# A change to a kernel

A Trainium2 kernel in raw Bass. Each change is traced through the code before it is run; then its result is given, and at the end why.

## The inputs

The reference program's inputs, by name, type and shape:

~~~text
x: float32 [3125, 256]
src: int32 [53125]
dst: int32 [53125]
L0_gnn_W1: float32 [256, 1024]
L0_gnn_b1: float32 [1024]
L0_gnn_g1: float32 [1024]
L0_gnn_beta1: float32 [1024]
L0_gnn_W2: float32 [1024, 512]
L0_gnn_b2: float32 [512]
L0_gnn_g2: float32 [512]
L0_gnn_beta2: float32 [512]
L0_gnn_W3: float32 [512, 256]
L0_gnn_b3: float32 [256]
L0_gnn_g3: float32 [256]
L0_gnn_beta3: float32 [256]
L0_mix_w_qkv: float32 [768, 256, 5]
L0_mix_bn_gamma: float32 [768]
L0_mix_bn_beta: float32 [768]
L0_mix_w_dw: float32 [768, 1, 5]
L0_mix_w_pw: float32 [768, 32, 1]
L0_mix_w_res: float32 [256, 512, 1]
L0_mix_b_res: float32 [256]
L0_ffn_attention_mask: float32 [8, 1, 1, 128]
L0_ffn_wr: float32 [256, 1]
L0_ffn_br: float32 [1]
L0_ffn_w1: float32 [256, 1024]
L0_ffn_b1: float32 [1024]
L0_ffn_w2: float32 [1024, 256]
L0_ffn_b2: float32 [256]
~~~

## The kernel

This version passes the check below. Parts that the changes do not touch are left out, as marked.

~~~python
from contextlib import ExitStack
import numpy as np
import concourse.bass as bass
from concourse import mybir
F32 = mybir.dt.float32
F16 = mybir.dt.float16
BF16 = mybir.dt.bfloat16
I32 = mybir.dt.int32
ALU = mybir.AluOpType
ACT = mybir.ActivationFunctionType
AX = mybir.AxisListType.X
N = 3125
E = 53125
P = 125
T = N // P
G = 5
D = 256
D1, D2, D3 = 1024, 512, 256
CW = G * P + 1
CH = CW // 2
NC = T // G
EC = 512
ER = -(-E // EC)
EQ = 4
HALO = 40
EW = EC + 2 * HALO
# ... lines 27 to 34 stand in the diff
PADE = NWIN * HALO + 4 * HALO
HUGE = 3e38
SHIFTS = 10
ROUNDS_EQ = HALO // SHIFTS
EQW = EC + HALO
EPS = 1e-5
F16_TOP = 32000.0
X_SCALE = 2048.0
BALL = float(np.float32(1.0 - 1e-5))
RMAX = float(np.arctanh(np.float64(np.float32(1.0 - 1e-5))))
# ... lines 45 to 50 stand in the diff
CHUNKS = (3, 4, 4, 2)
ROW = D + 3
AT_ROOT, AT_MEAN, AT_W = D, D + 1, D + 2
# ... lines 54 to 62 left out
FANNED = P // 16 * 16
PARTS_OF_ROWS = ((0, FANNED), (FANNED, P))
# ... lines 65 to 82 stand in the diff
class Steps:
    def __init__(self, eng, sem):
        self.eng, self.sem, self.base, self.k = eng, sem, 0, 0
    def did(self, ins):
        ins.then_inc(self.sem, 1)
        self.k += 1
    def settle(self):
        self.eng.wait_ge(self.sem, self.base + self.k)
# ... lines 91 to 96 left out
def free(ap, offset, dims):
    return bass.AP(ap.tensor, ap.offset + offset, [list(ap.ap[0])] + [list(d) for d in dims])
# ... lines 99 to 101 left out
def _build(ctx, nc, a, out, scratch):
    counts_dram, w_dram = scratch["counts"], scratch["w"]
    def sb(name, shape, dt):
        return ctx.enter_context(nc.sbuf_tensor(name, shape, dt))
    sems = {}
    def sem(name):
        if name not in sems:
            sems[name] = ctx.enter_context(nc.semaphore(name))
        return sems[name]
    def milestone(name):
        if name in PE_MILESTONES:
            return sem("pe_milestones")
        return sem("act_milestones" if name in ACT_MILESTONES else "dve_milestones")
# ... lines 115 to 117 left out
    big = sb("big", [128, 12800], F32)
# ... lines 119 to 121 left out
    wm = sb("wm", [128, 3328], F32)
    scr = sb("scr", [128, 15328], F32)
    ident = sb("ident", [128, 128], F32)
# ... lines 125 to 131 stand in the diff
        o = at[region]
        at[region] = o + n
        assert at[region] <= t.shape[1], (region, at[region])
        return t[:, o:o + n]
    x_rows = rows[:P, :].rearrange("p (t d) -> p t d", t=T)
    x2 = rows[:P, :].bitcast(F16).rearrange("p (t h d) -> p t h d", t=T, h=2)
# ... lines 138 to 143 stand in the diff
    h2in = big[:P, :].bitcast(F16).rearrange("p (t h d) -> p t h d", t=T, h=2)
    xn2 = big[:P, 0:T * ROW].rearrange("p (t d) -> p t d", t=T)
# ... lines 146 to 155 left out
    f2 = wb[:, 0:2048].rearrange("p (k n) -> p k n", k=8)
    f1s = wa[:, :].bitcast(F16).rearrange("p (c h n) -> p c h n", c=4, h=2)
# ... lines 158 to 163 stand in the diff
    g3r, be3r = wm[:P, 1792:2048], wm[:P, 2048:2304]
    fb2r, wrr = wm[:P, 2304:2560], wm[:P, 2560:2816]
    fb2r_slots = wm[:SL, 2304:2560]
    sT = take("scr", NT * CW).rearrange("p (m c) -> p m c", m=NT)
    veps = take("scr", CW)
    tdiv = take("scr", CW)
# ... lines 170 to 175 stand in the diff
    chosen = gram[:, 1, :].rearrange("p (h n) -> p h n", h=2)
    wdp, wdt, wds = (acc[:ER, s * EW:(s + 1) * EW] for s in range(3))
    at_edges = at["scr"]
    esrc_i = take("scr", EW)[:ER].bitcast(I32)
    edst_i = take("scr", EW)[:ER].bitcast(I32)
    esrc = take("scr", EW)[:ER]
    ekey = take("scr", EW)[:ER]
    edp = take("scr", EW)[:ER]
    edt = take("scr", EW)[:ER]
    wkey = take("scr", EW)[:ER]
    fwd = take("scr", EC)[:ER]
    bwd = take("scr", EC)[:ER]
# ... lines 188 to 190 left out
    evalue = late.bitcast(F16)
# ... lines 192 to 195 left out
    alike = [scr[:ER, s * SHIFTS * EQW // 2:(s + 1) * SHIFTS * EQW // 2].bitcast(F16).rearrange(
# ... lines 197 to 241 left out
    for _, k in SEARCH:
# ... lines 243 to 262 left out
    def c_(n):
        return take("col", n)
# ... lines 265 to 273 left out
    bng, bnb, bns, bnt, wdw, tmp6 = (c_(NT) for _ in range(6))
    zcol = c_(2)
# ... lines 276 to 280 left out
    ss1 = c_(4)
    bound = c_(8)
# ... lines 283 to 288 stand in the diff
    g_scale, g_back, hid_back, out_back = (c_(1) for _ in range(4))
    ocol, oroot = c_(G)[:P], c_(G)[:P]
    n4, f4 = (col[:P, T * n:T * n + T] for n in (1, 2))
    flagf, flagi = c_(1), c_(1).bitcast(I32)
# ... lines 293 to 316 left out
    xpoly, z_scale, z_shift = wv, y_scale, y_back
    wpieces = [(wa[:, c * 512:(c + 1) * 512], w1s[:, c]) for c in range(4)]
# ... lines 319 to 324 stand in the diff
        return psum[:, 5:7, 0:4 * P]
    def pair(i, p=128):
# ... lines 327 to 334 left out
    def turned_home(c, n, hx, j=None):
# ... lines 336 to 344 left out
    edt16 = acc[:ER, o + T:o + T + EC // 2].bitcast(BF16)
    edp16 = acc[:ER, (T - G) * D + CW + 3 * P:(T - G) * D + CW + 3 * P + EC // 2].bitcast(BF16)
    wtemp = [acc[:, o + T:o + T + 256].bitcast(F16),
             acc[:, (T - G) * D + CW + 3 * P:(T - G) * D + CW + 3 * P + 256].bitcast(F16)]
    umax_row = [acc[0:1, o:o + CW] for o in ((T - G) * D, (T - 2 * G) * D)]
    def quarter(j, width):
# ... lines 351 to 367 stand in the diff
        if c < W1_PIECES:
            return spare[:, 128 + 256 * (c - 2):384 + 256 * (c - 2)].bitcast(F16)
# ... lines 370 to 377 left out
    def _(sp):
        def load(dst, src, name):
            sp.dma_start(dst, src).then_inc(sem(name), 16)
        def load_rows(dst, src, name):
            for lo, hi in PARTS_OF_ROWS:
                sp.dma_start(dst[lo:hi], src[lo:hi]).then_inc(sem(name), 16)
# ... lines 384 to 408 left out
        far = sp.value_load(flagi[0:1, 0:1], min_val=0, max_val=1)
# ... lines 410 to 490 left out
    def _(pool):
        done = Steps(pool, sem("pool_steps"))
# ... lines 493 to 498 left out
        pool.memset(wp[:, :, :], 0.0).then_inc(sem("blocks_cleared"), 1)
# ... lines 500 to 503 left out
        pool.affine_select(out=ident[:, :], in_=ident[:, :], compare_op=ALU.not_equal, fill=1.0, base=0,
                           pattern=[[-1, 128]], channel_multiplier=1).then_inc(sem("ident_ready"), 1)
        pool.wait_ge(sem("ident_ready"), 1)
# ... lines 507 to 509 left out
        pool.iota(iop_all[:P].bitcast(BF16), pattern=[[1, P], [0, 2]], base=0, channel_multiplier=0,
                  allow_small_or_imprecise_dtypes=True).then_inc(sem("ident_ready"), 1)
        pool.iota(tiles25, pattern=[[1, T]], base=0, channel_multiplier=0,
                  allow_small_or_imprecise_dtypes=True).then_inc(sem("iota_ready"), 1)
        pool.iota(group_of, pattern=[[0, 1]], base=0, channel_multiplier=1,
                  allow_small_or_imprecise_dtypes=True).then_inc(sem("iota_ready"), 1)
# ... lines 516 to 525 stand in the diff
        cells = counts_dram.rearrange("t p (n o) -> (t p n) o", o=1)
        def landing(n):
# ... lines 528 to 595 left out
        done.did(dve.scalar_tensor_tensor(out=key, in0=esrc, scalar=float(N), in1=edp,
                                          op0=ALU.mult, op1=ALU.add))
        done.settle()
        done.did(dve.scalar_tensor_tensor(out=key, in0=est, scalar=float(P * (N - 1)), in1=key,
                                          op0=ALU.mult, op1=ALU.add))
        done.did(dve.scalar_tensor_tensor(out=edp, in0=edt, scalar=-float(P), in1=edp, op0=ALU.mult, op1=ALU.add))
# ... lines 602 to 612 left out
    def _(dve):
        done = Steps(dve, sem("dve_steps"))
        def layernorm_stats(src, width, n, t):
            parts = max(1, width // 512)
# ... lines 617 to 681 left out
        def half_batch(b):
            ohp, oht = onehot[HOME[b]]
            if HOME_FREE[b]:
                dve.wait_ge(sem("degree_used"), HOME_FREE[b])
            done.did(dve.tensor_tensor(ohp, free(edp16, b * DB, [[2, DB // 2], [0, P], [1, 2]]),
                                       free(iop, 0, [[0, DB // 2], [2, P], [1, 2]]), ALU.is_equal))
            dve.tensor_tensor(oht, free(edt16, b * DB, [[2, DB // 2], [0, TW], [1, 2]]),
                              free(iop, 0, [[0, DB // 2], [2, TW], [1, 2]]), ALU.is_equal).then_inc(
                sem("onehot_done"), 1)
        dve.wait_ge(sem("edges_loaded"), 32)
        edge_keys(dve, done, ekey, esrc, edp, edt, wkey)
# ... lines 693 to 743 stand in the diff
            done.did(dve.tensor_tensor(gw[:, k, 0:512], bank(2 * k, 128, 512), wq[:, k, 0:512], ALU.mult))
# ... lines 745 to 756 stand in the diff
        done.settle()
        dve.wait_ge(milestone("bnroot_done"), AFTER["bnroot_done"])
        done.did(dve.reciprocal(tmp6, tmp6))
        done.settle()
        done.did(dve.tensor_tensor(bns, tmp6, bng, ALU.mult))
# ... lines 762 to 773 stand in the diff
        self_ = free(esrc, HALO, [[1, EC]])
# ... lines 775 to 781 stand in the diff
                    fs = sem("far_steps")
                    per = KEY_STEPS + 3 * (EC // EB)
# ... lines 784 to 787 left out
                    into = fwd if side == 0 else bwd
# ... lines 789 to 796 left out
        done.did(dve.scalar_tensor_tensor(out=bwd, in0=bwd, scalar=2.0e7, in1=free(ekey, HALO, [[1, EC]]),
                                          op0=ALU.mult, op1=ALU.add))
        done.settle()
        dve.tensor_scalar(bwd, bwd, 2.0e7, None, ALU.min).then_inc(milestone("index_ready"), 1)
# ... lines 801 to 807 stand in the diff
        dve.wait_ge(sem("iota_ready"), 2)
        dve.wait_ge(sem("ident_ready"), 2)
# ... lines 810 to 815 left out
        dve.tensor_scalar(reach, tiles25[:ER], least_tile, group_of, ALU.is_ge, ALU.mult).then_inc(
            milestone("reach_ready"), 1)
        dve.wait_ge(milestone("reach_turned"), AFTER["reach_turned"])
        dve.tensor_reduce(needed, bank(6, T, ER), AX, ALU.max).then_inc(milestone("needed_ready"), 1)
        done.did(dve.tensor_reduce(quarters, free(ident[:, :], 0, [[1, T], [TW, 4]]), AX, ALU.add))
# ... lines 821 to 826 stand in the diff
        def all_degrees():
            dve.wait_ge(sem("degree_used"), sum(DEGREE_RUNS))
# ... lines 829 to 892 left out
        def quotients(c, n):
            sides = []
            for k in (n, n + 1):
                src, half = part_of(c, k)
# ... lines 897 to 910 left out
        def key(c, n):
            src, half = part_of(c, n)
# ... lines 913 to 915 left out
        def weigh(c, n):
            src, half = part_of(c, n)
# ... lines 918 to 1032 left out
        def step1(t, b, b4, loaded, before=2):
# ... lines 1034 to 1207 left out
        done.did(dve.scalar_tensor_tensor(out=fits, in0=earlier[:, 1, :], scalar=wanted, in1=masks[:, 1, :],
                                          op0=ALU.is_lt, op1=ALU.mult))
        done.did(dve.scalar_tensor_tensor(out=slot, in0=earlier[:, 1, :], scalar=wanted, in1=earlier[:, 0, :],
                                          op0=ALU.min, op1=ALU.add))
# ... lines 1212 to 1214 left out
        done.did(dve.scalar_tensor_tensor(out=slot, in0=slot, scalar=float(SL * FAR), in1=chosen_now,
                                          op0=ALU.subtract, op1=ALU.mult))
# ... lines 1217 to 1221 left out
        done.did(dve.scalar_tensor_tensor(out=row_of, in0=tile_of, scalar=-float(SL), in1=slot, op0=ALU.mult,
                                          op1=ALU.add))
# ... lines 1224 to 1231 left out
        for lo, hi in ((0, 7), (7, PAIRS)):
# ... lines 1233 to 1282 left out
    def _(act):
        done = Steps(act, sem("act_steps"))
        act.wait_ge(sem("ident_ready"), 1)
        act.copy(ident16[:, :], ident[:, :]).then_inc(milestone("ident16_ready"), 1)
        act.preload_act_table(ACT.Sqrt)
        act.wait_ge(sem("eps_ready"), 4)
        def ground_roots(n, lo, hi):
            act.wait_ge(milestone(f"xvar_done{n}"), AFTER[f"xvar_done{n}"])
            act.activation(rstd[:, lo:hi], ca[:, lo:hi], ACT.Sqrt).then_inc(milestone(f"xroot_done{n}"), 1)
            act.wait_ge(milestone(f"ratio2_done{n}"), AFTER[f"ratio2_done{n}"])
            act.activation(cb[:, lo:hi], cb[:, lo:hi], ACT.Sqrt, scale=float(D)).then_inc(
# ... lines 1294 to 1296 left out
        def z_rows(c):
            for t in range(c * G, c * G + G):
# ... lines 1299 to 1310 stand in the diff
        z_rows(0)
        z_rows(1)
        turned_z(0)
# ... lines 1314 to 1329 stand in the diff
        squares = [(wa[:, c * 512:(c + 1) * 512], 512, None, ss1[:, c:c + 1]) for c in range(4)]
        for L, (w, nk, width, g) in enumerate(((w2, 8, D2, g1c), (w3, 4, D3, g2c))):
# ... lines 1332 to 1334 left out
        def weight_squares(lo, hi):
# ... lines 1336 to 1338 left out
            for w, width, g, into in squares[lo:hi]:
                done.settle()
                done.did(act.activation(junk[:, 0:width], w, ACT.Square, scale=1.0 if g is None else g,
                                        accum_out=into))
            if hi == len(squares):
                done.settle()
                act.activation(ssb[:, 0:8], be1c, ACT.Square).then_inc(sem("squares_done"), 1)
                act.activation(ssb[:, 8:12], be2c, ACT.Square).then_inc(sem("squares_done"), 1)
        def scale_roots():
# ... lines 1348 to 1350 left out
            act.activation(bound[:, 0:6], bank(5, 128, 6, 16), ACT.Sqrt).then_inc(milestone("bounds_read"), 1)
# ... lines 1352 to 1392 left out
        def spread(c, m):
            act.wait_ge(sem("s_done"), c * NT + (m + 1))
            act.activation(halves(sTs[c % 2][:, m, :]), pair(m % 2), ACT.Relu if m < 4 else ACT.Copy).then_inc(
                sem("s_evac"), 1)
            square(pair(m % 2), c, NT + m)
        def out_square(c, n):
            act.wait_ge(sem("o_done"), c * 4 + (n + 1))
            src, half = (hTs[c % 2], n) if n < 2 else (sTs[c % 2], n - 2)
# ... lines 1401 to 1404 left out
        def out_keep(c):
            act.wait_ge(sem("out_summed"), c + 1)
            act.copy(outs_kept, bank(4, 128, 3 * P)).then_inc(sem("out_kept"), 1)
        def out_root(c):
            act.wait_ge(sem("out_turned"), c + 1)
            act.activation(oroot, bank(4, P, G, 432), ACT.Sqrt, scale=1.0 / RMAX ** 2).then_inc(sem("out_rooted"), 1)
        def mixed_norms(c):
            for j in range(G):
# ... lines 1413 to 1415 left out
                act.activation(sqjunk, accv[:, t, :], ACT.Square, accum_out=n4[:, t:t + 1]).then_inc(
                    sem("n4_done"), 1)
        def veps_made(c):
            act.wait_ge(sem("norm_spread"), c + 1)
            act.wait_ge(sem("qk_done"), 4 * c)
            act.activation(halves(veps), pair(0), ACT.Relu, scale=1.0 / RMAX ** 2, bias=minus_one).then_inc(
                sem("u_done"), 1)
            act.wait_ge(sem("u_done"), c + 1)
            act.activation(veps, veps, ACT.Sqrt, scale=1e-30, bias=tiny).then_inc(sem("veps_done"), 1)
            act.activation(halves(umax_row[c % 2]), pair(0, 1), ACT.Relu, scale=1.0 / RMAX ** 2,
# ... lines 1426 to 1435 stand in the diff
            if (c, at) == (2, 3):
                pieces_high(0, W1_PIECES)
# ... lines 1438 to 1489 left out
        def turn_in(t, k_tiles, g, be, layer):
            act.wait_ge(sem(f"trx{layer}_done"), t + 1)
            act.wait_ge(sem(f"h{layer}_done"), t)
            for k in range(k_tiles):
                last = act.activation(xT[:, k, :], bank(5 + k // 4, 128, P, (k % 4) * P), ACT.Identity,
                                      scale=g[:, k:k + 1], bias=be[:, k:k + 1])
# ... lines 1496 to 1499 left out
        def high(t, width, tile, layer):
# ... lines 1501 to 1526 left out
        def step1(t, b, before=2):
# ... lines 1528 to 1548 left out
        def ffn_norms():
            act.wait_ge(sem("ffnw_loaded"), 32)
            for n in range(4):
                w = (wa, wb)[n // 2]
                done.did(act.activation(fjunk, w[:, n % 2 * 1024:(n % 2 + 1) * 1024], ACT.Square,
                                        accum_out=ssf[:, n:n + 1]))
# ... lines 1555 to 1576 left out
        step2(T, 1, last=True)
# ... lines 1578 to 1587 left out
        def base_row(t, upto):
# ... lines 1589 to 1595 left out
            act.activation(accv[:, t, :], pre[1][:, 0:D], ACT.Identity,
                           scale=one_more, bias=mean_part).then_inc(sem("sum_done"), 1)
        def router_sum(t):
            act.wait_ge(sem("wprod_done"), t + 1)
            act.activation(pre[1][:, D:2 * D], pre[1][:, D:2 * D], ACT.Identity,
                           accum_out=xn2[:, t, AT_W:AT_W + 1]).then_inc(sem("w_done"), 1)
# ... lines 1602 to 1624 left out
        def high_part(q):
# ... lines 1626 to 1629 left out
            act.activation(gT16[:, q % GR, 0, 0:width], gtemp[q % GR][:, 0:width], ACT.Identity,
                           scale=g_scale).then_inc(sem("ghigh_done"), 1)
        for c, tiles in enumerate(CHUNKS):
            for m in range(8):
# ... lines 1634 to 1637 left out
                act.activation(gtemp[q % GR][:, 0:tiles * SL], inner(q), ACT.Gelu_apprx_tanh,
                               scale=hid_back, bias=fb1c[:, m:m + 1]).then_inc(sem("gelu_done"), 1)
# ... lines 1640 to 1647 left out
    def _(pe):
        def mm(o, l, r, start, stop):
            return pe.matmul(o, l, r, start=start, stop=stop)
# ... lines 1651 to 1657 stand in the diff
                mm(bank(6, ER, EC), ident16[:ER, 0:ER], alike[r % 2][:, k, HALO:HALO + EC], first, final)
                last = mm(bank(7, ER, EC), ident16[:ER, 0:ER], alike[r % 2][:, k, behind:behind + EC], first, final)
            if hi == SHIFTS:
                last.then_inc(sem("alike_used"), 1)
        def turn_edges(name, b, tile):
            pe.wait_ge(milestone(f"{name}_ready"), AFTER[f"{name}_ready"])
            for g in range(EQ):
                last = pe.transpose(bank(b, 128, ER, g * ER), tile[:, g * 128:(g + 1) * 128], ident[:ER, 0:ER])
            last.then_inc(milestone(f"{name}_turned"), 1)
        def turn_reach():
            pe.wait_ge(milestone("reach_ready"), AFTER["reach_ready"])
            pe.transpose(bank(6, T, ER), reach, ident[:ER, 0:ER]).then_inc(milestone("reach_turned"), 1)
        def turn_needed():
            pe.wait_ge(milestone("needed_ready"), AFTER["needed_ready"])
            pe.transpose(bank(6, 1, T, 128), needed, ident[:T, 0:T]).then_inc(milestone("needed_turned"), 1)
        def degree(b):
            ohp, oht = onehot[HOME[b]]
            pe.wait_ge(sem("onehot_done"), b + 1)
            if b == DEGREE_RUNS[0]:
                pe.wait_ge(sem("ft_done"), G)
            for j in range(DB):
                last = mm(psum[TW * (j % 4):TW * (j % 4) + TW, 5, 0:P], oht[:, j // 2, :, j % 2],
                          ohp[:, j // 2, :, j % 2], b in (0, DEGREE_RUNS[0]) and j < 4,
# ... lines 1681 to 1697 stand in the diff
                pe.wait_ge(sem("z_done"), t + 1)
                mm(bank(0, 128, D + 1), zv[:, t, 0:128], zv[:, t, :], t == 0, False)
                last = mm(bank(0, 128, 129, LOWER), zv[:, t, 128:256], zv[:, t, 128:257], False, t == T - 1)
            return last
# ... lines 1702 to 1728 stand in the diff
                for k in range(2):
                    last = mm(bank(b, 128, n1 - n0, o), gram[:, k, m * 128:(m + 1) * 128], wq[:, k, n0:n1],
# ... lines 1731 to 1754 stand in the diff
            pe.wait_ge(sem("ft_done"), (NC - 1) * G)
# ... lines 1756 to 1758 left out
        def degrees_and_bounds():
            pe.wait_ge(sem("degree_kept"), 2)
            pe.wait_ge(milestone("squares_summed"), AFTER["squares_summed"])
            mm(bank(5, 128, 7, 16), ones[:, :], sums7, True, True).then_inc(milestone("bounds_done"), 1)
            mm(bank(5, P, T, 256), degree4, quarters, True, True).then_inc(milestone("degree_summed"), 1)
# ... lines 1764 to 1774 left out
        def norm_spread(c):
            pe.wait_ge(sem("norm_kept"), c + 1)
            pe.wait_ge(sem("s_evac"), c * NT + NT)
            pe.wait_ge(sem("sq_done"), c * 12 + 12)
            if c == 0:
                pe.wait_ge(sem("chosen_ready"), 4)
# ... lines 1781 to 1783 left out
        def hidden(c, m):
            if m >= 2:
                pe.wait_ge(sem("h_done"), c * NT + (m - 1))
            elif c >= 1:
                pe.wait_ge(sem("row_kept"), c)
                pe.wait_ge(sem("s_evac"), c * NT + (m - 1))
                pe.wait_ge(sem("sq_done"), c * 12 + (m - 1))
# ... lines 1791 to 1800 stand in the diff
        def spread(c, lo=0, hi=NT):
            hT = hTs[c % 2]
            for m in range(lo, hi):
                if m < 2:
                    pe.wait_ge(sem("h_done"), c * NT + (m + 5))
                else:
                    pe.wait_ge(sem("s_evac"), c * NT + (m - 1))
                    pe.wait_ge(sem("sq_done"), c * 12 + (NT + m - 1))
                pe.wait_ge(sem("h_done"), c * NT + (m + 1))
                for h in range(2):
                    last = mm(bank(2 * (m % 2) + h, 128, CH), wp[:, m, :], hT[:, m, h * CH:(h + 1) * CH], True, True)
                last.then_inc(sem("s_done"), 1)
                if m % 2 == 1:
                    norm_pair(c, 2 + m // 2)
        def part_of(c, n):
            return (hTs[c % 2], n) if n < 2 else (sTs[c % 2], n - 2)
        def key_sums(c, n):
            src, half = part_of(c, n)
# ... lines 1819 to 1827 left out
        def res(c, j):
            for n in range(4):
                src, half = part_of(c, n)
# ... lines 1831 to 1833 left out
        def outs(c):
# ... lines 1835 to 1837 left out
            for n in range(4):
                src, half = part_of(c, n)
# ... lines 1840 to 1850 left out
        def outs_rest(c):
            for j in range(AHEAD[c], G):
                if j == 4 and c == 0:
                    pe.wait_ge(sem("degree_kept"), 1)
                if j == 4 and c == 1:
                    pe.wait_ge(milestone("dinv_read"), AFTER["dinv_read"])
                    pe.wait_ge(milestone("bounds_read"), AFTER["bounds_read"])
# ... lines 1858 to 1868 left out
        def degrees(c, at):
            for b in range(*HALF_BATCHES[c][at]) if c < len(HALF_BATCHES) else ():
                degree(b)
# ... lines 1872 to 1891 stand in the diff
                outs(c - 1)
            if c == 2:
                degrees_and_bounds()
# ... lines 1895 to 1901 stand in the diff
            degrees(c, 0)
# ... lines 1903 to 1928 left out
        def aggregate(layer, t, k, b, parts, visit, free_sem, free_at, between=()):
# ... lines 1930 to 1984 left out
        def product2(t, lo=0, hi=8):
# ... lines 1986 to 1996 left out
        def step1(t, k, i, before=2):
# ... lines 1998 to 2142 left out
        "wdw": tiles(v["L0_mix_w_dw"][order, 0, 2]), "wpw": np.ascontiguousarray(wpw),
# ... lines 2144 to 2160 left out
~~~

## The check

Each version is built for the chip and then run in the instruction-level simulator with its race detector on. The run must end, and the outputs must be finite and agree with the reference within bounds. A version can fail by a data race, a semaphore race, a deadlock, NaN or inf, wrong values, a read of memory that it has not written, or a refusal by the build. The simulator fills memory that was never written with NaN and refuses most reads of bytes that still belong to an earlier tile.

## Change 1, to the kernel above

~~~diff
--- before.py
+++ after.py
@@ -27,8 +27,8 @@
 NWIN = -(-E // HALO)
 EB = 32
 DB = 16
-EARLY = 11
-DEGREE_RUNS = (22, 10)
+EARLY = 2
+DEGREE_RUNS = (18, 14)
 ROWS_A_GROUP = 4
 GROUPS = ER // ROWS_A_GROUP
 IN_GROUP = EQ * ROWS_A_GROUP
@@ -45,6 +45,7 @@
 ROUND = 1.5 * 2 ** 23
 NT = 6
 NORMED = 256.0
+Z_SCALE = 1024.0
 GR = 4
 KSEL = N // 2 - 1
 SL = 122
@@ -65,18 +66,18 @@
 ROWS_IN = 16 * len(PARTS_OF_ROWS)
 ACT_MILESTONES = (
     "ident16_ready", "xroot_done0", "norm_done0", "log_done0", "xroot_done1", "norm_done1", "log_done1", "zcol_done",
-    "zrow_done", "bnroot_done", "value_kept", "bounds_read",
+    "zrow_done", "wqroot_done", "bnroot_done", "value_kept", "bounds_read",
     "droot_done", "n4root_done", "tanh_done", "fnorm_done",
 )
 DVE_MILESTONES = (
     "xvar_done0", "ratio2_done0", "ratio_done0", "zscale_ready0", "xvar_done1", "ratio2_done1", "ratio_done1",
-    "zscale_ready1", "flag_part", "flag_ready", "gram_copied",
-    "wp_done", "bnvar_done", "bn_done", "index_ready", "value_ready", "edges_ready", "reach_ready", "needed_ready",
+    "zscale_ready1", "gram_copied",
+    "wqscale_done", "bnvar_done", "bn_done", "flag_part", "flag_ready", "index_ready", "value_ready", "edges_ready", "reach_ready", "needed_ready",
     "needs_ready", "squares_summed", "dinv_read", "scales_ready", "be2w_read", "n4_ready", "f4_ready", "fscale_done",
     "router_done",
 )
 PE_MILESTONES = (
-    "flag_sum", "zsum_done", "zcol_spread", "gram_turned", "gw_done", "bnsum_done", "index_turned",
+    "zsum_done", "zcol_spread", "wq_summed", "gram_turned", "gw_done", "wq_read", "bnsum_done", "flag_sum", "index_turned",
     "value_turned", "reach_turned", "needed_turned", "bounds_done", "degree_summed", "be2w_done", "fsum_done",
 )
 AFTER = {name: n + 1 for names in (ACT_MILESTONES, DVE_MILESTONES, PE_MILESTONES) for n, name in enumerate(names)}
@@ -125,7 +126,7 @@
     ones = sb("ones", [128, 128], F32)
     ident16 = sb("ident16", [128, 128], F16)
     kones = sb("kones", [128, 128], F32)
-    col = sb("col", [128, 855], F32)
+    col = sb("col", [128, 859], F32)
     at = {"scr": 0, "col": 0, "wm": 0, "big": 0}
     def take(region, n):
         t = {"scr": scr, "col": col, "wm": wm, "big": big}[region]
@@ -138,6 +139,7 @@
     accv = acc[:P, 0:T * D].rearrange("p (t d) -> p t d", t=T)
     zv = acc[:P, :].rearrange("p (t d) -> p t d", t=T)
     zT = take("big", 2 * NC * CW).rearrange("p (k c) -> p k c", k=2)
+    z16 = big[:, 0:2 * NC * CW].bitcast(F16).rearrange("p (k h c) -> p k h c", k=2, h=2)
     hT0 = take("big", NT * CW).rearrange("p (m c) -> p m c", m=NT)
     sq3 = take("big", 3 * CW).rearrange("p (m c) -> p m c", m=3)
     tdiv2 = take("big", CW)
@@ -158,6 +160,7 @@
     f2s = wb[:, 0:2048].bitcast(F16).rearrange("p (c h n) -> p c h n", c=4, h=2)
     zi = wb[:P, 0:3072].bitcast(F16)
     wq = take("wm", 2 * 768).rearrange("p (k n) -> p k n", k=2)
+    wq16 = wm[:, 0:2 * 768].bitcast(F16).rearrange("p (k h n) -> p k h n", k=2, h=2)
     wp = take("wm", NT * 128).rearrange("p (m n) -> p m n", m=NT)
     wres = take("wm", 4 * D).rearrange("p (k n) -> p k n", k=4)
     b1r, b2r, b3r = wm[:P, 0:1024], wm[:P, 1024:1536], wm[:P, 1536:1792]
@@ -170,6 +173,8 @@
     spare = take("scr", 3 * D)
     degree4, junk = spare[:, 0:P], spare[:, 128:128 + 512]
     sq = [sq3[:, m, :] for m in range(3)] + [take("scr", CW)]
+    wq_high = scr[:, at["scr"] - 882:at["scr"] - 882 + 768].bitcast(F16).rearrange("p (k n) -> p k n", k=2)
+    assert at["scr"] - 882 == SHIFTS * EQW
     gram = take("scr", 512).rearrange("p (k n) -> p k n", k=2)
     bresr = take("scr", 256)[:P]
     sqjunk = gram[:P, 0, :]
@@ -283,6 +288,7 @@
     w1_scale, w1_back, gw2_scale, gw2_back = (c_(1) for _ in range(4))
     y_scale, y_back, h2_scale = (c_(T)[:P] for _ in range(3))
     eps_x = c_(1)
+    ssq, wq_scale, wq_back = c_(2), c_(1), c_(1)
     minus_one, tiny = c_(1), c_(1)
     ssf, fnorm = c_(5), c_(3)
     f_scale, f_back = c_(2), c_(2)
@@ -319,6 +325,12 @@
     wpieces += [(wb[:, c * 512:(c + 1) * 512], w2s[:, c]) for c in range(8)]
     def bank(b, p, n, o=0):
         return psum[:p, b, o:o + n]
+    def z_parts(c, h):
+        b = 2 + c % 2 * 3
+        third = 4 if c % 2 == 0 else 1
+        parts = [(z16[:, k, h, c * CW:c * CW + 4 * P], bank(b + k, 128, 4 * P)) for k in range(2)]
+        return parts + [(z16[:, :, h, c * CW + 4 * P:c * CW + 5 * P],
+                         bank(third, 128, 2 * P).rearrange("p (k q) -> p k q", k=2))]
     def turned(b, n):
         return psum[:, b, :].bitcast(F16)[:, 0:n * (P + 1)].rearrange("p (n q) -> p n q", n=n)[:, :, 0:P]
     def turned_halves():
@@ -351,17 +363,18 @@
         return psum[32 * j:32 * j + 32, 4, 0:width]
     def res_bank(j):
         return bank(j if j < 4 else 5, P, D)
-    HOME = [b % 3 if b < 21 else (b - 21) % 2 for b in range(sum(DEGREE_RUNS))]
+    HOME = [b % 3 if b < DEGREE_RUNS[0] else (b - DEGREE_RUNS[0]) % 2 for b in range(sum(DEGREE_RUNS))]
     HOME_FREE = [max([p + 1 for p in range(b) if HOME[p] == HOME[b]], default=0) for b in range(len(HOME))]
-    HALF_BATCHES = (((11, 12), (12, 12), (12, 14), (14, 17), (17, 20), (20, 22)),
-                    ((22, 23), (23, 23), (23, 25), (25, 28), (28, 30), (30, 32)))
+    HALF_BATCHES = (((2, 3), (3, 3), (3, 6), (6, 10), (10, 14), (14, 18)),
+                    ((18, 20), (20, 20), (20, 23), (23, 27), (27, 30), (30, 32)))
     PIECES_AT = {(3, 5): (0, 4)}
     ROWS_AT = {(3, 5): (0, 12)}
     W1_PIECES = 4
     ROW_BUFFERS = 4 * NC
     def row_buffer(t):
         c, k, n = t % ROW_BUFFERS // 4, t % 4 // 2, t % 2
-        return zT[:P, k, c * CW + n * D:c * CW + (n + 1) * D]
+        o = k * NC * CW + n * (NC * CW // 2) + c * CH
+        return big[:P, o:o + D]
     def piece_buffer(c):
         if c < 2:
             return wtemp[c]
@@ -516,10 +529,23 @@
         pool.wait_ge(sem("ident_ready"), 2)
         done.did(pool.memset(zv[:, :, D:D + 1], 1.0))
         done.settle()
-        pool.memset(free(zT, P * G, [[NC * CW, 2], [CW, NC], [1, 1]]), 0.0).then_inc(sem("ident_ready"), 1)
+        pool.memset(free(z16, P * G, [[NC * CW, 4], [CW, NC], [1, 1]]), 0.0).then_inc(sem("ident_ready"), 1)
         pool.wait_ge(sem("ident_ready"), 3)
         pool.wait_ge(sem("zi_ready"), 1)
         pool.tensor_copy(zi[:, (T - 1) * P:T * P], ident[:P, 0:P]).then_inc(sem("zi_ready"), 1)
+        pool.wait_ge(sem("mixw_loaded"), 16 * 10)
+        for m in range(NT):
+            pool.tensor_scalar(wp[:, m, :], wp[:, m, :], wdw[:, m:m + 1], None, ALU.mult).then_inc(sem("wp_scaled"), 1)
+        pool.wait_ge(milestone("xvar_done0"), AFTER["xvar_done0"])
+        pool.wait_ge(milestone("zsum_done"), AFTER["zsum_done"])
+        pool.tensor_copy(edp16, free(edp, HALO, [[1, EC]])).then_inc(sem("dst16_ready"), 1)
+        pool.tensor_copy(edt16, free(edt, HALO, [[1, EC]])).then_inc(sem("dst16_ready"), 1)
+        pool.wait_ge(milestone("gw_done"), AFTER["gw_done"])
+        done.did(pool.memset(chosen, 0.0))
+        done.settle()
+        for j in range(4):
+            pool.memset(chosen[32 * j:32 * j + 1, j % 2, :], 1.0).then_inc(sem("chosen_ready"), 1)
+            pool.wait_ge(sem("chosen_ready"), j + 1)
         pool.wait_ge(sem("counts_cleared"), ROWS_IN * T)
         pool.wait_ge(milestone("edges_ready"), AFTER["edges_ready"])
         pool.wait_ge(milestone("value_kept"), AFTER["value_kept"])
@@ -693,51 +719,39 @@
         for n, (lo, hi) in enumerate(GROUND):
             row_statistics(lo, hi)
             ground_scale(n, lo, hi)
-        dstf = wkey
-        done.did(dve.tensor_copy(dstf, edst_i))
-        done.settle()
-        mid, nxt, far_ = (free(dstf, HALO + s, [[1, EC]]) for s in (0, 1, HALO))
-        done.did(dve.tensor_tensor(fwd, mid, nxt, ALU.is_gt))
-        done.did(dve.tensor_tensor(bwd, mid, far_, ALU.is_equal))
-        done.settle()
-        done.did(dve.scalar_tensor_tensor(out=bwd, in0=mid, scalar=float(N), in1=bwd, op0=ALU.is_lt, op1=ALU.mult))
-        done.settle()
-        done.did(dve.tensor_tensor(fwd, fwd, bwd, ALU.max))
-        done.settle()
-        dve.tensor_reduce(flagf[:ER], fwd, AX, ALU.max).then_inc(milestone("flag_part"), 1)
-        dve.wait_ge(milestone("flag_sum"), AFTER["flag_sum"])
-        done.did(dve.tensor_scalar(flagf[0:1], bank(7, 1, 1), 1.0, None, ALU.min))
-        done.settle()
-        dve.tensor_copy(flagi[0:1, 0:1], flagf[0:1]).then_inc(milestone("flag_ready"), 1)
-        dve.wait_ge(milestone("flag_ready"), AFTER["flag_ready"])
-        far = dve.value_load(flagi[0:1, 0:1], min_val=0, max_val=1)
-        def equality(r):
+        def z_low(c):
+            for n, ((into, src), (high, _)) in enumerate(zip(z_parts(c, 1), z_parts(c, 0))):
+                dve.wait_ge(sem("zT_done"), 3 * c + n + 1)
+                dve.scalar_tensor_tensor(out=into, in0=src, scalar=Z_SCALE, in1=high, op0=ALU.mult,
+                                         op1=ALU.subtract).then_inc(sem("zlow_done"), 1)
+        def equality(r, lo=0, hi=SHIFTS):
             if r >= 2:
                 dve.wait_ge(sem("alike_used"), r - 1)
-            dve.tensor_tensor(alike[r % 2], free(ekey, 0, [[0, SHIFTS], [1, EQW]]),
-                              free(ekey, 1 + r * SHIFTS, [[1, SHIFTS], [1, EQW]]), ALU.is_equal).then_inc(
-                sem("alike_ready"), 1)
-        done.settle()
-        equality(0)
-        equality(1)
-        dve.wait_ge(milestone("zsum_done"), AFTER["zsum_done"])
-        done.did(dve.tensor_copy(edp16, free(edp, HALO, [[1, EC]])))
-        done.did(dve.tensor_copy(edt16, free(edt, HALO, [[1, EC]])))
-        done.settle()
-        half_batch(0)
+            dve.tensor_tensor(alike[r % 2][:, lo:hi, :], free(ekey, 0, [[0, hi - lo], [1, EQW]]),
+                              free(ekey, 1 + r * SHIFTS + lo, [[1, hi - lo], [1, EQW]]), ALU.is_equal).then_inc(
+                sem("alike_ready"), hi - lo)
+        done.settle()
+        z_low(0)
+        z_low(1)
+        equality(0, 0, 5)
+        z_low(2)
+        equality(0, 5, 10)
+        z_low(3)
+        equality(1, 0, 5)
+        z_low(4)
+        equality(1, 5, 10)
         dve.wait_ge(milestone("zrow_done"), AFTER["zrow_done"])
         done.did(dve.scalar_tensor_tensor(out=gram[:, 0, :], in0=zspread, scalar=nzcol[:, 0:1], in1=bank(0, 128, D),
                                           op0=ALU.mult, op1=ALU.add))
         dve.scalar_tensor_tensor(out=gram[:, 1, 128:256], in0=zspread[:, 128:256], scalar=nzcol[:, 1:2],
                                  in1=bank(0, 128, 128, LOWER), op0=ALU.mult, op1=ALU.add).then_inc(milestone("gram_copied"), 1)
+        dve.wait_ge(milestone("wqroot_done"), AFTER["wqroot_done"])
+        done.did(dve.tensor_scalar(wq_back, wq_back, 1e-20, 1.0 / F16_TOP, ALU.max, ALU.mult))
+        done.settle()
+        dve.reciprocal(wq_scale, wq_back).then_inc(milestone("wqscale_done"), 1)
         dve.wait_ge(milestone("gram_turned"), AFTER["gram_turned"])
         dve.tensor_copy(gram[:, 1, 0:128], bank(4, 128, 128)).then_inc(sem("gram_whole"), 1)
-        half_batch(1)
-        dve.wait_ge(sem("mixw_loaded"), 16 * 10)
-        for m in range(NT):
-            last = dve.tensor_scalar(wp[:, m, :], wp[:, m, :], wdw[:, m:m + 1], None, ALU.mult)
-        last.then_inc(milestone("wp_done"), 1)
-        half_batch(2)
+        equality(2)
         dve.wait_ge(milestone("gram_copied"), AFTER["gram_copied"])
         dve.wait_ge(milestone("gw_done"), AFTER["gw_done"])
         for k in range(2):
@@ -745,12 +759,12 @@
             done.did(dve.tensor_tensor(gw[:, k, 512:768], bank(1, 128, 256, 256 * k), wq[:, k, 512:768], ALU.mult))
         done.settle()
         dve.tensor_tensor(gw[:, 0, :], gw[:, 0, :], gw[:, 1, :], ALU.add).then_inc(sem("wgw_done"), 1)
-        half_batch(3)
-        done.did(dve.memset(chosen, 0.0))
-        done.settle()
-        for j in range(4):
-            dve.memset(chosen[32 * j:32 * j + 1, j % 2, :], 1.0).then_inc(sem("chosen_ready"), 1)
-        half_batch(4)
+        dve.wait_ge(sem("wgw_done"), 1)
+        dve.wait_ge(milestone("wq_read"), AFTER["wq_read"])
+        for k in range(2):
+            dve.wait_ge(sem("wq_high"), k + 1)
+            dve.scalar_tensor_tensor(out=wq16[:, k, 0, :], in0=wq[:, k, :], scalar=wq_scale, in1=wq_high[:, k, :],
+                                     op0=ALU.mult, op1=ALU.subtract).then_inc(sem("wq_low"), 1)
         dve.wait_ge(milestone("bnsum_done"), AFTER["bnsum_done"])
         dve.tensor_scalar(tmp6, bank(3, 128, NT), 1.0 / N, None, ALU.mult).then_inc(milestone("bnvar_done"), 1)
         done.did(dve.tensor_scalar(bnt, bank(3, 128, NT, 16), 1.0 / N, None, ALU.mult))
@@ -762,12 +776,28 @@
         done.settle()
         done.did(dve.tensor_tensor(bnt, bnt, bns, ALU.mult))
         done.settle()
+        done.did(dve.tensor_scalar(bns, bns, wq_back, 1.0 / Z_SCALE, ALU.mult, ALU.mult))
+        done.settle()
         dve.tensor_tensor(bnt, bnb, bnt, ALU.subtract).then_inc(milestone("bn_done"), 1)
-        equality(2)
-        half_batch(5)
         equality(3)
-        for b in range(6, EARLY - 1):
-            half_batch(b)
+        dstf = wkey
+        done.did(dve.tensor_copy(dstf, edst_i))
+        done.settle()
+        mid, nxt, far_ = (free(dstf, HALO + s, [[1, EC]]) for s in (0, 1, HALO))
+        done.did(dve.tensor_tensor(fwd, mid, nxt, ALU.is_gt))
+        done.did(dve.tensor_tensor(bwd, mid, far_, ALU.is_equal))
+        done.settle()
+        done.did(dve.scalar_tensor_tensor(out=bwd, in0=mid, scalar=float(N), in1=bwd, op0=ALU.is_lt, op1=ALU.mult))
+        done.settle()
+        done.did(dve.tensor_tensor(fwd, fwd, bwd, ALU.max))
+        done.settle()
+        dve.tensor_reduce(flagf[:ER], fwd, AX, ALU.max).then_inc(milestone("flag_part"), 1)
+        dve.wait_ge(milestone("flag_sum"), AFTER["flag_sum"])
+        done.did(dve.tensor_scalar(flagf[0:1], bank(5, 1, 1, 400), 1.0, None, ALU.min))
+        done.settle()
+        dve.tensor_copy(flagi[0:1, 0:1], flagf[0:1]).then_inc(milestone("flag_ready"), 1)
+        dve.wait_ge(milestone("flag_ready"), AFTER["flag_ready"])
+        far = dve.value_load(flagi[0:1, 0:1], min_val=0, max_val=1)
         dve.wait_ge(sem("alike_used"), ROUNDS_EQ)
         done.did(dve.tensor_copy(bwd, bank(7, ER, EC)))
         done.did(dve.tensor_copy(fwd, bank(6, ER, EC)))
@@ -775,7 +805,6 @@
         done.did(dve.tensor_tensor(self_, free(dstf, HALO, [[1, EC]]), self_, ALU.is_equal))
         done.settle()
         with dve.If(far > 0):
-            dve.wait_ge(sem("degree_used"), EARLY - 1)
             dve.memset(sqjunk[:, 0:1], 0.0).then_inc(sem("window_used"), 1)
             with dve.Fori(1, NWIN) as w:
                 for side in (0, 1):
@@ -801,7 +830,8 @@
         dve.scalar_tensor_tensor(out=fwd, in0=fwd, scalar=1.0, in1=self_, op0=ALU.add, op1=ALU.add).then_inc(
             milestone("value_ready"), 1)
         done.did(dve.tensor_reduce(least_tile, free(edt, HALO, [[1, EC]]), AX, ALU.min))
-        half_batch(EARLY - 1)
+        dve.wait_ge(sem("dst16_ready"), 2)
+        half_batch(0)
         dve.wait_ge(milestone("index_turned"), AFTER["index_turned"])
         at_r = free(bank(6, 128, EQ * ER), 0, [[1, ER], [ER, EQ]])
         dve.tensor_copy(eidx[:, :].rearrange("p (r g) -> p r g", g=EQ), at_r).then_inc(milestone("edges_ready"), 1)
@@ -821,6 +851,7 @@
         dve.wait_ge(milestone("needed_turned"), AFTER["needed_turned"])
         dve.tensor_scalar(needs[0:1, :], bank(6, 1, T, 128), 1.0, None, ALU.max).then_inc(milestone("needs_ready"), 1)
         done.settle()
+        half_batch(1)
         def first_degrees():
             dve.wait_ge(sem("degree_used"), DEGREE_RUNS[0])
             dve.tensor_copy(degree4, bank(5, 128, P)).then_inc(sem("degree_kept"), 1)
@@ -1299,12 +1330,9 @@
                 act.activation(zv[:, t, 0:D], x_rows[:, t, :], ACT.Identity, scale=z_scale[:, t:t + 1],
                                bias=z_shift[:, t:t + 1]).then_inc(sem("z_done"), 1)
         def turned_z(c):
-            for k in range(2):
-                act.wait_ge(sem("trz_done"), 3 * c + k + 1)
-                act.copy(zT[:, k, c * CW:c * CW + 4 * P], bank(2 + k, 128, 4 * P)).then_inc(sem("zT_done"), 1)
-            act.wait_ge(sem("trz_done"), 3 * c + 3)
-            act.copy(zT[:, :, c * CW + 4 * P:c * CW + 5 * P],
-                     bank(4, 128, 2 * P).rearrange("p (k q) -> p k q", k=2)).then_inc(sem("zT_done"), 1)
+            for n, (into, src) in enumerate(z_parts(c, 0)):
+                act.wait_ge(sem("trz_done"), 3 * c + n + 1)
+                act.activation(into, src, ACT.Copy, scale=Z_SCALE).then_inc(sem("zT_done"), 1)
         ground_roots(0, *GROUND[0])
         act.wait_ge(sem("ident_ready"), 3)
         act.wait_ge(milestone("zscale_ready0"), AFTER["zscale_ready0"])
@@ -1314,16 +1342,30 @@
         act.preload_act_table(ACT.Sqrt)
         ground_roots(1, *GROUND[1])
         act.wait_ge(milestone("zscale_ready1"), AFTER["zscale_ready1"])
+        z_rows(2)
+        turned_z(1)
+        z_rows(3)
+        z_rows(4)
         for c in range(2, NC):
-            z_rows(c)
-        for c in range(1, NC):
             turned_z(c)
+        act.wait_ge(sem("mixw_loaded"), 16 * 10)
+        for k in range(2):
+            act.activation(wq_high[:, k, :], wq[:, k, :], ACT.Square, accum_out=ssq[:, k:k + 1]).then_inc(
+                sem("wq_squared"), 1)
         act.wait_ge(milestone("zsum_done"), AFTER["zsum_done"])
         done.did(act.copy(zcol, free(bank(0, 128, 1, D), 0, [[LOWER + 128 - D, 2]])))
         done.settle()
         act.activation(nzcol, zcol, ACT.Copy, scale=-1.0 / N).then_inc(milestone("zcol_done"), 1)
         act.wait_ge(milestone("zcol_spread"), AFTER["zcol_spread"])
         act.copy(zspread, bank(1, 128, D)).then_inc(milestone("zrow_done"), 1)
+        act.wait_ge(milestone("wq_summed"), AFTER["wq_summed"])
+        act.activation(wq_back, bank(5, 128, 1, 410), ACT.Sqrt).then_inc(milestone("wqroot_done"), 1)
+        act.wait_ge(milestone("wqscale_done"), AFTER["wqscale_done"])
+        for k in range(2):
+            act.activation(wq_high[:, k, :], wq[:, k, :], ACT.Copy, scale=wq_scale).then_inc(sem("wq_high"), 1)
+        for k in range(2):
+            act.wait_ge(sem("wq_low"), k + 1)
+            act.copy(wq16[:, k, 1, :], wq_high[:, k, :]).then_inc(sem("wq_ready"), 1)
         act.wait_ge(milestone("bnvar_done"), AFTER["bnvar_done"])
         act.activation(tmp6, tmp6, ACT.Sqrt, bias=eps).then_inc(milestone("bnroot_done"), 1)
         act.wait_ge(milestone("bn_done"), AFTER["bn_done"])
@@ -1426,10 +1468,11 @@
                            bias=minus_one[0:1]).then_inc(sem("row_kept"), 1)
         for m in range(NT):
             spread(0, m)
+            if m == 1:
+                act.wait_ge(milestone("value_turned"), AFTER["value_turned"])
+                act.copy(evalue, bank(7, 128, EQ * ER)).then_inc(milestone("value_kept"), 1)
         norm_keep(0)
         veps_made(0)
-        act.wait_ge(milestone("value_turned"), AFTER["value_turned"])
-        act.copy(evalue, bank(7, 128, EQ * ER)).then_inc(milestone("value_kept"), 1)
         def besides(c, at):
             if c == 2 and at == 0:
                 scale_roots()
@@ -1651,7 +1694,7 @@
         pe.wait_ge(sem("ident_ready"), 3)
         pe.wait_ge(milestone("ident16_ready"), AFTER["ident16_ready"])
         def count_alike(r, lo=0, hi=SHIFTS):
-            pe.wait_ge(sem("alike_ready"), r + 1)
+            pe.wait_ge(sem("alike_ready"), r * SHIFTS + hi)
             for k in range(lo, hi):
                 first, final = r + k == 0, r * SHIFTS + k == HALO - 1
                 behind = HALO - 1 - r * SHIFTS - k
@@ -1681,17 +1724,20 @@
                           b in (DEGREE_RUNS[0] - 1, sum(DEGREE_RUNS) - 1) and j >= DB - 4)
             last.then_inc(sem("degree_used"), 1)
         def turn_z(c):
+            b = 2 + c % 2 * 3
             for k in range(2):
                 pe.wait_ge(sem("z_done"), G * c + 4)
-                pe.wait_ge(sem("zT_done"), 3 * c - 3 + k + 1 if c else 0)
+                if c >= 2:
+                    pe.wait_ge(sem("zlow_done"), 3 * c - 6 + k + 1)
                 for j in range(4):
-                    last = pe.transpose(bank(2 + k, 128, P, j * P), zv[:, G * c + j, k * 128:(k + 1) * 128],
+                    last = pe.transpose(bank(b + k, 128, P, j * P), zv[:, G * c + j, k * 128:(k + 1) * 128],
                                         ident[:P, 0:P])
                 last.then_inc(sem("trz_done"), 1)
             pe.wait_ge(sem("z_done"), G * c + 5)
-            pe.wait_ge(sem("zT_done"), 3 * c)
+            if c >= 2:
+                pe.wait_ge(sem("zlow_done"), 3 * c - 3)
             for k in range(2):
-                last = pe.transpose(bank(4, 128, P, k * P), zv[:, G * c + 4, k * 128:(k + 1) * 128], ident[:P, 0:P])
+                last = pe.transpose(bank(4 if c % 2 == 0 else 1, 128, P, k * P), zv[:, G * c + 4, k * 128:(k + 1) * 128], ident[:P, 0:P])
             last.then_inc(sem("trz_done"), 1)
         def gram_rows(lo, hi):
             for t in range(lo, hi):
@@ -1702,27 +1748,27 @@
         turn_z(0)
         gram_rows(0, 8)
         turn_z(1)
-        gram_rows(8, 12)
+        gram_rows(8, 14)
         turn_z(2)
-        gram_rows(12, 14)
-        pe.wait_ge(milestone("flag_part"), AFTER["flag_part"])
-        mm(bank(7, 1, 1), ones[:ER, 0:1], flagf[:ER], True, True).then_inc(milestone("flag_sum"), 1)
         gram_rows(14, 16)
         turn_z(3)
         gram_rows(16, 20)
         turn_z(4)
         gram_rows(20, T).then_inc(milestone("zsum_done"), 1)
-        pe.wait_ge(milestone("flag_ready"), AFTER["flag_ready"])
+        pe.wait_ge(sem("zlow_done"), 12)
         count_alike(0, 0, 3)
         pe.wait_ge(milestone("zcol_done"), AFTER["zcol_done"])
         for k in range(2):
             last = mm(bank(1, 128, 128, k * 128), free(zcol[:, k:k + 1], 0, [[0, 128]]), ident[:, :], True, True)
         last.then_inc(milestone("zcol_spread"), 1)
-        count_alike(0, 3, 6)
-        count_alike(0, 6, SHIFTS)
+        pe.wait_ge(sem("wq_squared"), 2)
+        for k in range(2):
+            last = mm(bank(5, 128, 1, 410), ones[:, :], ssq[:, k:k + 1], k == 0, k == 1)
+        last.then_inc(milestone("wq_summed"), 1)
+        count_alike(0, 3, SHIFTS)
         pe.wait_ge(milestone("gram_copied"), AFTER["gram_copied"])
         pe.wait_ge(sem("mixw_loaded"), 16 * 10)
-        pe.wait_ge(sem("zT_done"), 3 * NC)
+        pe.wait_ge(sem("zlow_done"), 3 * NC)
         pe.transpose(bank(4, 128, 128), gram[:, 0, 128:256], ident[:, :]).then_inc(milestone("gram_turned"), 1)
         def weigh_gram_halves(m):
             for n0, n1, b, o in ((0, 512, 2 * m, 0), (512, 768, 1, m * 256)):
@@ -1731,24 +1777,23 @@
                               k == 0, k == 1)
             return last
         weigh_gram_halves(1)
-        degree(0)
         pe.wait_ge(sem("gram_whole"), 1)
         weigh_gram_halves(0).then_inc(milestone("gw_done"), 1)
-        degree(1)
         for m in range(NT):
             for k in range(2):
-                mm(bank(3, 128, 1, 16 + m), wq[:, k, m * 128:(m + 1) * 128], zcol[:, k:k + 1], k == 0, k == 1)
-        degree(2)
+                last = mm(bank(3, 128, 1, 16 + m), wq[:, k, m * 128:(m + 1) * 128], zcol[:, k:k + 1], k == 0, k == 1)
+        last.then_inc(milestone("wq_read"), 1)
+        count_alike(1, 0, 5)
         pe.wait_ge(sem("wgw_done"), 1)
         for m in range(NT):
             last = mm(bank(3, 128, 1, m), gw[:, 0, m * 128:(m + 1) * 128], ones[:, 0:1], True, True)
         last.then_inc(milestone("bnsum_done"), 1)
-        count_alike(1)
-        degree(3)
-        degree(4)
+        count_alike(1, 5, SHIFTS)
+        count_alike(2)
         pe.wait_ge(milestone("bn_done"), AFTER["bn_done"])
-        pe.wait_ge(milestone("wp_done"), AFTER["wp_done"])
-        pe.wait_ge(sem("zT_done"), 3 * NC)
+        pe.wait_ge(sem("wq_ready"), 2)
+        pe.wait_ge(sem("wp_scaled"), NT)
+        pe.wait_ge(sem("zlow_done"), 3 * NC)
         def bias_product():
             pe.wait_ge(sem("layerw_loaded"), 48)
             pe.wait_ge(sem("cols_loaded"), 80)
@@ -1791,10 +1836,11 @@
                 if c >= 2:
                     pe.wait_ge(sem("ft_done"), (c - 2) * G + 2 * m + 2)
             for k in range(2):
-                for h in range(2):
-                    o = c * CW + h * CH
-                    last = mm(bank(2 * (m % 2) + h, 128, CH), wq[:, k, m * 128:(m + 1) * 128],
-                              zT[:, k, o:o + CH], k == 0, k == 1)
+                for hx, hw in ((0, 0), (1, 0), (0, 1)):
+                    for h in range(2):
+                        o = c * CW + h * CH
+                        last = mm(bank(2 * (m % 2) + h, 128, CH), wq16[:, k, 1 - hw, m * 128:(m + 1) * 128],
+                                  z16[:, k, hx, o:o + CH], k == 0 and (hx, hw) == (0, 0), k == 1 and (hx, hw) == (0, 1))
             last.then_inc(sem("qkv_done"), 1)
             if m in (3, 5):
                 norm_pair(c, m // 2 - 1)
@@ -1872,20 +1918,19 @@
         for m in range(NT):
             hidden(0, m)
             if m == 2:
-                count_alike(2)
-            if m == 4:
-                degree(5)
-        count_alike(3)
-        for b in range(6, EARLY - 1):
-            degree(b)
-        spread(0)
+                count_alike(3)
+                pe.wait_ge(milestone("flag_part"), AFTER["flag_part"])
+                mm(bank(5, 1, 1, 400), ones[:ER, 0:1], flagf[:ER], True, True).then_inc(milestone("flag_sum"), 1)
+        spread(0, 0, 2)
+        turn_edges("index", 6, bwd)
+        turn_edges("value", 7, fwd)
+        spread(0, 2, 4)
+        turn_reach()
+        spread(0, 4, NT)
         norm_pair(0, 5)
         norm_spread(0)
-        turn_edges("index", 6, bwd)
-        turn_edges("value", 7, fwd)
-        turn_reach()
         turn_needed()
-        BETWEEN = {(0, 5): HALF_BATCHES[0][2], (1, 1): (23, 25), (1, 2): (25, 26), (1, 3): (26, 27), (1, 4): (27, 28)}
+        BETWEEN = {(0, 5): HALF_BATCHES[0][2], (1, 1): (20, 22), (1, 2): (22, 23), (1, 3): (23, 25), (1, 4): (25, 27)}
         for c in range(NC):
             key_sums(c, 0)
             if c >= 1:
@@ -1895,7 +1940,8 @@
             if c >= 1:
                 outs_turned(c - 1)
             if c == 0:
-                degree(EARLY - 1)
+                for b in range(EARLY):
+                    degree(b)
             key_sums(c, 1)
             if c >= 1:
                 outs_rest(c - 1)
~~~

### Trace

1. Hunks in order.
   - Constants: `EARLY` 11→2, `DEGREE_RUNS` (18, 14), `Z_SCALE`; the three milestone lists; `col` 855→859.
   - Views: `z16` over `zT`, `wq16` over `wq`, `wq_high` in `scr`; new columns `ssq`, `wq_scale`, `wq_back`; `z_parts` banks 2,3,4 / 5,6,1.
   - `HOME`, `HALF_BATCHES` and `row_buffer`.
   - Pool: pad memset on `z16`, `wp` scaling, `edp16`/`edt16`, `chosen`.
   - DVE: `z_low`, split `equality`, `wq_scale`, low half of `wq`, `bns` rescale, flag block moved to bank 5, half batches later.
   - ACT: `turned_z`, `wq` squares, high half, `value_kept` earlier.
   - PE: alternating z banks, `wq_summed`, `wq_read`, fp16 products in `hidden`, turns between spreads, `BETWEEN`.

2. Milestone order. DVE now issues `gram_copied`, `wqscale_done`, `bnvar_done`, `bn_done`, `flag_part`, `flag_ready`, `index_ready`, `value_ready`: the list's order. ACT issues `zcol_done`, `zrow_done`, `wqroot_done`, `bnroot_done`, `value_kept`. PE issues `zsum_done`, `zcol_spread`, `wq_summed`, `gram_turned`, `gw_done`, `wq_read`, `bnsum_done`, `flag_sum`, `index_turned`. All three agree with their tuples, and each semaphore has one incrementing engine.

3. Space and aliasing. The new columns take 2+1+1 = 4, matching 859. In `scr`, `sT` 3756 + `veps` 626 + `tdiv` 626 + `spare` 768 + `sq[3]` 626 = 6402; 6402−882 = 5520 = 10·552, so the assert holds. `wq_high` is 5520..6288, `alike` ends at 5520, and `gram` starts at 6402. It shares words with `sq[3]` (5776..6402) and the end of `junk` (5136..5648). Can `sq[3]` be written too soon? The hidden products follow `pe.wait_ge(sem("wq_ready"), 2)`, which follows the last read of `wq_high`; closed. `junk` is written by later ACT work, after the same copies and after `wq_low`.

4. z banks. PE writes for c=0 banks 2,3,4; c=1 banks 5,6,1; c=2 returns to 2,3,4 with waits `zlow_done` ≥ 1, 2, then 3. Those are `z_low(0)`'s three increments, and each `z_low` first waits `zT_done` 3c+n+1, so both readers are finished and ACT and DVE never read one part together. For c=4 the waits are 7, 8, 9 = `z_low(2)`. The Trainium skill warns that two engines in one bank × quadrant collide even read against read; the waits cover that.
   Bank 6 for counting and bank 1 for `zcol_spread` follow `zlow_done` 12, the end of c=3. `gram_turned` (bank 4) and the weighing into bank 2 follow 15.

5. Does the z order block? ACT: rows 0,1, turn 0, rows 2, turn 1, rows 3,4, turns 2..4. PE: `turn_z(1)` needs `z_done` 10, `gram_rows(8, 14)` needs 14, `turn_z(2)` needs 15 and `z_low(0)`. DVE reaches `z_low(0)` after the ground scales; `z_low(1)` needs `zT_done` 6, obtained after rows 2. `turn_z(3)` needs `zlow_done` 4, 5, 6, from `z_low(1)`. No cycle.

6. `z16` layout. Words 0..6260 hold k,h blocks of 3130 fp16. The pad memset strides 3130 four times and 626 five times from 625: every pad column. Moving operands start at c·626 or c·626+313, a 2-byte multiple, which is legal for fp16. `row_buffer` uses k·3130 + n·1565 + c·313, 256 words inside the 313 of chunk c, so freeing still follows chunks.

7. Splitting `wq` in place. `wq16[:, k, 0, :]` writes byte 2n of block k while `wq[:, k, :]` is read at 4n: never ahead of the read, and fp32 input with two SBUF tensors stays at one element per cycle. Other readers: PE ends at `wq_read`; DVE's own `gw` products end before `wgw_done`, waited; ACT's high read of k ends at `wq_high` k+1, waited. ACT then overwrites half 1 only after `wq_low` k+1. Every earlier reader is ordered. DVE lost its own `mixw_loaded` wait, but its `wq` read follows `gw_done`, and PE waited for `mixw_loaded` before that.

8. Values. `hidden` adds high·high, low z·high w, high z·low w; start only at k=0 on the first, stop at k=1 on the last, in each of two banks. The scale is 1024/`wq_back`, undone by `bns`·`wq_back`/1024, applied after `bnt` used the old `bns` and settled. With `wq_back` = norm/32000, scaled weights stay below 32000. For z the closing bound is not printed, but 1024 leaves a range of ±63 in fp16, against an `RMAX` of about 6.

9. `alike_ready` now counts shifts. Rounds 0 and 1 give 5, 10, 15, 20; the PE waits 3, 10, 15, 20, 30, 40. `equality(2)` waits `alike_used` 1, given by `count_alike(0, 3, SHIFTS)` before PE waits `gram_copied`. `equality(3)` waits 2, given after `bnsum_done` and before `bn_done` is needed. Round 3 is counted inside `hidden(0)`, before any spread result can land in `sT`, which overlies `alike`.

10. Flag in bank 5. A `first_mm` clears bits over the bank × quadrant; would that spoil degree sums? `flag_sum` precedes `degree(0)` in the PE program, and `degree(0)` waits `onehot_done`, issued by DVE after the flag read. `wq_summed` and its ACT read are earlier still. The late `flag_ready` could block SP if `mixw_loaded` loads follow its `value_load`; those SP lines are left out, so nothing is found there.

11. Turns between spreads. ACT waits `value_turned` after `spread(0, 1)`; PE turns index and value after issuing s 0 and 1. `norm_pair(0, 2)` falls there and its body is left out; its pair index points to squares ACT has already made. DVE's `value_ready` needs `alike_used` 4 and `flag_sum`, both issued in `hidden(0)`. Bank 6 for `turn_reach` follows `reach_ready`, which follows DVE's read into `eidx`. No cycle in the printed lines.

12. Pool's new work. `edp16` lies in `acc` under `zv`; its write waits `zsum_done`, after all PE reads of `zv`. Reading `edp` waits `xvar_done0`, a DVE milestone later than `edge_keys`. The consumer `half_batch(0)` waits `dst16_ready` 2. `chosen` is cleared after `gw_done`, the last PE read of `gram`; `norm_spread` waits `chosen_ready` 4. `wp` is scaled after `mixw_loaded` and PE waits `wp_scaled` 6. All operands are in SBUF, as Pool needs.

13. Degree batches. Batches 0, 1, then 2..18 and 18..32 are covered once; `BETWEEN` gives 3..6, then 20..22, 22..23, 23..25, 25..27, equal to the grouped ranges. Homes: 17 uses home 2, 18 home 0. In (6, 10), batch 9 needs `degree_used` 7, so DVE waits for PE inside one group; in (23, 27) batch 26 needs `degree(24)`, at (1, 3). Whether PE gets there without later DVE work lies in left-out lines. The old (25, 28) on two homes also paused inside its group, but that does not settle the new one.

14. Weighing. No printed line fails. The riskiest new access is the in-place `wq16` low half, closed by the `wq_read`, `wgw_done` and `wq_high` waits. What remains is a possible hang from the larger degree groups or SP's late flag. The forecast is a pass.

Verdict before the run: it passes the check (chance of passing: 68 in 100).

### Result

The version passed the check. It also gave the right result on a Trainium2 chip.

## Why change 1 passed

A near version produced NaN or inf:

~~~text
NonfiniteError: big has 614 nan elements, 1.5325479233226837%
~~~

From that version to this one:

~~~diff
--- before.py
+++ after.py
@@ -374,5 +374,6 @@
     def row_buffer(t):
         c, k, n = t % ROW_BUFFERS // 4, t % 4 // 2, t % 2
-        return zT[:P, k, c * CW + n * D:c * CW + (n + 1) * D]
+        o = k * NC * CW + n * (NC * CW // 2) + c * CH
+        return big[:P, o:o + D]
     def piece_buffer(c):
         if c < 2:
~~~

It holds because the row buffers moved with z's layout. `z16` splits each k block into two halves, h = 0 and 1, of 1565 words, so a chunk takes 313 words in each half instead of 626 in one piece. `hidden` reads `z16[:, k, hx, o:o+CH]`. The new `o = k * NC * CW + n * (NC * CW // 2) + c * CH` puts a row of D = 256 words inside chunk c's own 313 words, with n choosing the half, so a row covers only z of its own chunk.

The near version kept `c * CW + n * D`. Its row for c = 0, n = 1 covers words 256 to 511, while chunk 1's high half is at words 313 to 625. A row written by ACT's `rows_high` before chunk 4 is read, such as one for c = 2 at words 1252 to 1507, on chunk 4's high half, can therefore land on z that `hidden(4, m)` still has to read.

The message fits: 614 elements at 1.53255% make 40064 = 128 · 313, the shape of one `CH`-wide moving operand. fp32 words read as fp16 give NaN in about one low half in 32, roughly 611 for 125 full partitions. The message names `big` but no chunk; chunk 4, the last to be read, is likely, but the waits around the row writes are left out. The rule comes from the code: a buffer reused chunk by chunk must follow the layout in which the chunks are read.

The trace in hindsight. Step 6 decided it: "256 words inside the 313 of chunk c" is the property the near version lacks. Its "freeing still follows chunks" also rested on waits around the row writes that are left out. Step 14 ranked the in-place `wq16` write as riskiest; the near run shows `row_buffer` as a place where a near version of this change did break.

The pass settles in the simulator the doubts of steps 10, 11 and 13: SP behind the late `flag_ready`, the unseen `norm_pair` body, and the larger degree groups, where batch 9 needs `degree_used` 7 and batch 26 needs `degree(24)`. Step 8's range for z rested on an unprinted bound; this run stayed within the check. The chip run is reported right as well.

To carry over. When a change repacks a buffer, here one fp32 array into fp16 high and low halves, recompute the word range of every other view that reuses its freed pieces, and check that each range stays inside the chunk whose release it waits for.
